# Two transformer layers with attention and top-k mixture-of-experts routing

A Trainium2 kernel in raw Bass, and a series of changes to it. Each change is traced through the code, then its result is given.

The kernel gives each engine its own instruction stream and orders the streams with semaphores. In the first stage PE transposes normalized tokens, projects queries, keys, values and gate scores, and walks a fixed `plan` of units in which "max" rows, "exp" score tiles, routing and expert work are interleaved. SP stores the three bf16 parts of the query and key projections to DRAM and reloads them as `qs` and `ks`, ACT takes roots and copies PSUM, DVE runs norms, row maxima and `route`, and pool masks the diagonal tiles and scatters token rows to the experts' buffer. Several SBUF and PSUM buffers are reused as views of one another, for example `wvg` over `xs` and `ps_t` over `ps_row`.

## The inputs

The reference program's inputs, by name, type and shape:

~~~text
L0_attn_hidden_states: float32 [1, 2048, 256]
L0_attn_w_qkv: float32 [768, 256]
L0_attn_w_o: float32 [256, 256]
L0_ffn_Wg: float32 [16, 256]
L0_ffn_balance_bias: float32 [16]
L0_ffn_W1: float32 [16, 256, 128]
L0_ffn_W2: float32 [16, 128, 256]
L1_attn_W: float32 [256, 768]
L1_attn_b: float32 [768]
L1_ffn_w_router: float32 [256, 16]
L1_ffn_we1: float32 [16, 256, 128]
L1_ffn_we3: float32 [16, 256, 128]
L1_ffn_we2: float32 [16, 128, 256]
L1_ffn_ws1: float32 [256, 512]
L1_ffn_ws3: float32 [256, 512]
L1_ffn_ws2: float32 [512, 256]
~~~

## The kernel

This version passes the check below. Parts that the changes do not touch are left out, as marked.

~~~python
from contextlib import ExitStack
import concourse.bass as bass
from concourse import mybir
ALU = mybir.AluOpType
ACT = mybir.ActivationFunctionType
F32 = mybir.dt.float32
BF16 = mybir.dt.bfloat16
I32 = mybir.dt.int32
U32 = mybir.dt.uint32
AX_X = mybir.AxisListType.X
P = 128
S = 2048
D = 256
T = S // P
KH = D // P
CH = 512
C = S // CH
TC = CH // P
NH = 16
HD = D // NH
HG = 4
NG = NH // HG
E = 16
HID = 128
HS = 512
TOP0, TOP1 = 2, 4
NT0 = S * TOP0 // P + E - 1
NT1 = S * TOP1 // P + E - 1
EPAD = 8
IN_RANGE = "the routing counts from zero and takes the minimum with E - 1"
EPS = 1e-5
NEG = -1e30
PARTS = 3
Q_PART = [0, 0, 0, 1, 1, 2]
K_PART = [0, 1, 2, 0, 1, 0]
TERMS = len(Q_PART)
KROWS = TERMS * HD
MDMA = PARTS
MROWS = KROWS + PARTS
class Steps:
    def __init__(self, eng, sem):
        self.eng, self.sem, self.n = eng, sem, 0
    def __call__(self, instruction):
        instruction.then_inc(self.sem, 1)
        self.n += 1
    def sync(self):
        self.eng.wait_ge(self.sem, self.n)
    def then(self, instruction):
        self(instruction)
        self.sync()
class Memory:
    def __init__(self, nc, ctx):
        self.nc, self.ctx = nc, ctx
    def sb(self, name, shape, dt=F32):
        return self.ctx.enter_context(self.nc.sbuf_tensor(name, shape, dt))
    def ps(self, name, shape, dt=F32):
        return self.ctx.enter_context(self.nc.psum_tensor(name, shape, dt))
    def sem(self, name):
        return self.ctx.enter_context(self.nc.semaphore(name))
    def scratch(self, name, shape, dt=F32):
        return self.nc.dram_tensor(name, shape, dt, kind="Internal").ap()
def inverse_deviation(dve, step, stat, c, std_wanted, std_ready):
    var, std, tmp = stat["var"], stat["std"], stat["tmp"]
    cs = slice(c * TC, (c + 1) * TC)
    dve.wait_ge(std_wanted, c + 1)
    dve.wait_ge(std_ready, c + 1)
    step.then(dve.reciprocal(std[:, cs], std[:, cs]))
    step.then(dve.tensor_tensor(tmp[:, cs], std[:, cs], std[:, cs], ALU.mult))
    step.then(dve.tensor_tensor(tmp[:, cs], tmp[:, cs], var[:, cs], ALU.mult))
    step.then(dve.tensor_scalar(tmp[:, cs], tmp[:, cs], -0.5, 1.5, ALU.mult, ALU.add))
    step.then(dve.tensor_tensor(std[:, cs], std[:, cs], tmp[:, cs], ALU.mult))
def normalized(dve, step, x, xn, stat, i):
    step(dve.tensor_scalar(xn[:, i, 0:D], x[:, i, :], stat["mv"][:, i, 0:1], stat["std"][:, i:i + 1],
                           ALU.subtract, ALU.mult))
def norm_stats(dve, step, x, stat, c, std_wanted):
    tiles = range(c * TC, (c + 1) * TC)
    for i in tiles:
        step(dve.bn_stats(stat["bn"][:, i, :], x[:, i, :]))
    step.sync()
    for i in tiles:
        step(dve.bn_aggr(stat["mv"][:, i, :], stat["bn"][:, i, :]))
    step.sync()
    dve.tensor_scalar(stat["var"][:, c * TC:(c + 1) * TC], stat["mv"][:, c * TC:(c + 1) * TC, 1], EPS, None,
                      ALU.add).then_inc(std_wanted, 1)
def norm_apply(dve, step, x, xn, stat, c, std_wanted, std_ready):
    inverse_deviation(dve, step, stat, c, std_wanted, std_ready)
    for i in range(c * TC, (c + 1) * TC):
        normalized(dve, step, x, xn, stat, i)
    step.sync()
def route(dve, step, r, scores, top, tiles, eps, factor, masks_ready, ranks_ready, ranks, slots_ready, ranks_read=None):
# ... lines 91 to 120 left out
    step(dve.scalar_tensor_tensor(r["weight"][:, :, 0:top], best[:, :, 0:top], factor,
                                  r["sum"][:, :].unsqueeze(2).to_broadcast([P, T, top]), ALU.mult, ALU.mult))
    if ranks_read is not None:
        yield "weights"
    dve.wait_ge(ranks_ready, ranks)
    count, before, total, rank = r["count"], r["before"], r["total"], r["ps_rank"]
    step.then(dve.tensor_copy(count[:, :, :], r["ps_count"].rearrange("p (i e) -> p e i", e=E)))
    if ranks_read is not None:
        dve.tensor_copy(r["rank"], r["ps_rank"]).then_inc(ranks_read[0], 1)
        dve.wait_ge(*ranks_read)
# ... lines 131 to 135 left out
    yield
    step.then(dve.tensor_scalar(total[:, :], before[:, :, T - 1], float(P - 1), None, ALU.add))
    yield
    step.then(dve.tensor_copy(r["total_i"][:, :], total[:, :]))
    yield
    step.then(dve.tensor_scalar(r["total_i"][:, :], r["total_i"][:, :], 7, None, ALU.arith_shift_right))
    yield
    step.then(dve.tensor_copy(total[:, :], r["total_i"][:, :]))
    yield
    step.then(dve.tensor_tensor_scan(r["end"][:, :], r["ones_e"][:, :], total[:, :], 0.0, ALU.mult, ALU.add))
    yield
    step.then(dve.tensor_tensor(total[:, :], r["end"][:, :], total[:, :], ALU.subtract))
    yield
    step.then(dve.tensor_scalar(total[:, :], total[:, :], float(P), None, ALU.mult))
    yield
    step.then(dve.tensor_tensor(before[:, :, :], before[:, :, :], count[:, :, :], ALU.subtract))
    yield
    step.then(dve.tensor_tensor(before[:, :, :], before[:, :, :],
                                total[:, :].unsqueeze(2).to_broadcast([P, E, T]), ALU.add))
    yield
    step.then(dve.tensor_tensor(count[:, :, :], rank.rearrange("p (i e) -> p e i", e=E),
                                before[:, :, :], ALU.add))
    yield
    for k in range(top):
        step.then(dve.tensor_tensor(r["any"][:, :, :], r["hot"][:, k, :, :],
                                    count[:, :, :].rearrange("p e i -> p i e"), ALU.mult))
        yield
        step.then(dve.tensor_reduce(r["slotf"][:, k, :], r["any"][:, :, :], AX_X, ALU.add))
        dve.tensor_copy(r["slot"][:, k, :], r["slotf"][:, k, :]).then_inc(slots_ready, 1)
        yield
    step.then(dve.tensor_tensor(r["ended"][:, 0:tiles, :], r["end"][0:1, :].unsqueeze(1).to_broadcast([1, tiles, E]),
                                r["iota_t"][0:1, 0:tiles].unsqueeze(2).to_broadcast([1, tiles, E]), ALU.is_le))
    yield
    step.then(dve.tensor_reduce(r["tilef"][:, 0:tiles], r["ended"][:, 0:tiles, :], AX_X, ALU.add))
    yield
    step.then(dve.tensor_scalar(r["tilef"][:, 0:tiles], r["tilef"][:, 0:tiles], float(E - 1), None, ALU.min))
    yield
    dve.tensor_copy(r["tile_e"][:, EPAD:EPAD + tiles], r["tilef"][:, 0:tiles]).then_inc(slots_ready, 1)
def route_ranks(pe, r, masks_ready):
    pe.wait_ge(masks_ready, 1)
    flat = r["any16"][:, :, :].rearrange("p i e -> p (i e)")
    pe.matmul(r["ps_rank"], r["before16"][:, :], flat, start=True, stop=True)
    return pe.matmul(r["ps_count"], r["ones16"][:, :], flat, start=True, stop=True)
PB = 4
def load_keys(eng, m, g, tokens, done):
    for t in range(TERMS):
        src = m.qk_parts[K_PART[t], D + g * HG * HD:D + (g + 1) * HG * HD, tokens]
        eng.dma_start(m.ks[g % 2][t * HD:(t + 1) * HD, :, tokens], src.rearrange("(h d) t -> d h t", d=HD)).then_inc(done, 16)
def load_queries(eng, m, g, c, done):
    for t in range(TERMS):
        src = m.qk_parts[Q_PART[t], g * HG * HD:(g + 1) * HG * HD, c * CH:(c + 1) * CH]
        eng.dma_start(m.qs[c][t * HD:(t + 1) * HD, :, :], src.rearrange("(h d) t -> d h t", d=HD)).then_inc(done, 16)
def load_first_group(eng, m, c):
    for n in range(4 * c, 4 * c + 4):
        eng.wait_ge(m.parts_out[n], 16)
    load_keys(eng, m, 0, slice(c * CH, (c + 1) * CH), m.first_in[c])
    load_queries(eng, m, 0, c, m.first_in[c])
CLEAR = 16
HEAD = 11
TURNED = 16
def clear(eng, m, buf, first, last, done):
    for at in range(first, last, CLEAR):
        n = min(CLEAR, last - at)
        eng.dma_start(buf.rearrange("(j p) d -> p j d", p=P)[:, at:at + n, :],
                      m.zeros[:, :].unsqueeze(1).to_broadcast([P, n, D])).then_inc(done, 16)
def common(nc, m):
    m.x = m.sb("x_res", [P, T, D])
    m.ident = m.sb("ident", [P, P])
    m.ident16 = m.sb("ident16", [P, P], BF16)
    m.ones_f = m.sb("ones_f", [P, P])
    m.ones16 = m.sb("ones16", [P, P], BF16)
    m.before_f = m.sb("before_f", [P, P])
    m.before16 = m.sb("before16", [P, P], BF16)
    m.mask_f = m.sb("mask_f", [P, P])
    m.mask16 = m.sb("mask16", [P, P], BF16)
    m.iota_i = m.sb("iota_i", [P, P], I32)
    m.iota_f = m.sb("iota_f", [P, P])
    m.within = m.sb("within", [P, E * T])
# ... lines 214 to 216 left out
    m.r = {
# ... lines 218 to 220 left out
        "count": m.sb("count", [P, E, T]), "before": m.sb("before", [P, E, T]), "total": m.sb("total", [P, E]),
        "total_i": m.sb("total_i", [P, E], I32), "end": m.sb("end", [P, E]),
        "slotf": m.sb("slotf", [P, TOP1, T]), "slot": m.sb("slot", [P, TOP1, T], U32),
        "ended": masks[0:1, :, :, :].rearrange("p k i e -> p (k i e)")[:, 0:NT1 * E].rearrange("p (t e) -> p t e", e=E),
        "tilef": m.sb("tilef", [1, NT1]), "tile_e": m.sb("tile_e", [1, EPAD + NT1 + 3 * EPAD], I32),
        "iota_e": m.iota_f[:, 0:E].unsqueeze(1), "iota_t": m.iota_f, "ones_e": m.ones_f[:, 0:E],
        "within": m.within, "before16": m.before16, "ones16": m.ones16,
    }
    m.xd0 = m.scratch("xd0", [NT0 * P, D])
    m.xd1 = m.scratch("xd1", [NT1 * P, D])
    m.yd0 = m.scratch("yd0", [NT0 * P, D])
    m.yd1 = m.scratch("yd1", [NT1 * P, D])
    m.qk_parts = m.scratch("qk_parts", [PARTS, 2 * D, S], BF16)
TURN_AHEAD = 5
RANKS_AT = 18
FIRST_ROWS = 10
LOAD_AHEAD = 4
ROW_COST, TURN_COST, EXP_COST = 0.1, 1.0, 0.2
def attention_plan():
    def exps(g, c):
        return [("exp", g, c, k, pair) for k in range(TC * (c + 1)) for pair in range(HG // 2)]
    def maxes(g, c):
        out = []
        for i in range(TC):
            for j in range(c):
                out += [("max", g, c, [(h, i, j, CH)]) for h in range(HG)]
            w = (i + 1) * P
            per = CH // w
            per = 4 if per >= 4 else 2 if per >= 2 else 1
            out += [("max", g, c, [(h, i, c, w) for h in range(h0, h0 + per)]) for h0 in range(0, HG, per)]
        return out
    pairs = [(g, c) for g in range(NG) for c in range(C)]
    exp_units = [u for p in pairs for u in exps(*p)]
    rows = []
    for n, pair in enumerate(pairs):
        mine = maxes(*pair)
        if n:
            mine.insert(min(4, len(mine)), ("turn", *pairs[n - 1]))
        rows += mine
    rows.append(("turn", *pairs[-1]))
    rows.insert(RANKS_AT, ("rank",))
    def row_cost(u):
        return TURN_COST if u[0] in ("turn", "rank") else ROW_COST + len(u[3]) * u[3][0][3] / CH
    def exp_cost(u):
        return EXP_COST + 2 * (1 - max(0, u[3] - TC * u[2]) * P / CH)
# ... lines 266 to 275 left out
    for at, u in enumerate(exp_units):
        for count, by in deadlines:
            if by <= at:
                while done < count:
                    plan.append(rows[done])
                    done += 1
        ahead = [(rows_upto[count] - rows_upto[done]) / (exps_upto[by] - exps_upto[at])
                 for count, by in deadlines if by > at and count > done]
        debt += max(ahead, default=0) * exp_cost(u)
        plan.append(u)
        while done < len(rows) and debt >= row_cost(rows[done]) / 2:
            if rows[done][0] == "max" and at < release.get(rows[done][1:3], 0):
                break
            debt -= row_cost(rows[done])
            plan.append(rows[done])
            done += 1
    return with_experts(plan)
DISPATCH_AT = 12
MOE_START = 48
MOE_SPACE = 4.25
SUM_SPACE = 3
def with_experts(plan):
    moe = {}
    for slot in range(NT0 + 3):
        for k, name in enumerate("xhgy"):
            if 0 <= slot - k < NT0:
                moe.setdefault(MOE_START + int(MOE_SPACE * slot) + k, []).append((name, slot - k))
    first_sum = max(moe) + 14
    for i in range(T):
        moe.setdefault(first_sum + SUM_SPACE * i, []).append(("sum", i))
    for i in range(T):
        moe.setdefault(first_sum + SUM_SPACE * (i - 2), []).append(("fetch", i))
    out, at = [], 0
    for u in plan:
        out.append(u)
        if u[0] == "exp":
            at += 1
            out += moe.pop(at, [])
    for at in sorted(moe):
        out += moe[at]
    return out
def stage_first(nc, m, a):
    plan = attention_plan()
    exps = [u for u in plan if u[0] == "exp"]
    rows = [u for u in plan if u[0] not in ("exp", "sum", "fetch")]
    turns = [u for u in plan if u[0] == "turn"]
    row_of = {u[0:2]: n for n, u in enumerate(rows) if u[0] in "xhgy"}
    rank_at = rows.index(("rank",))
    assert plan[TURNED - 1] == ("turn", 0, 0) and all(u[0] == "max" for u in plan[:TURNED - 1])
    with ExitStack() as ctx:
        l = Memory(nc, ctx)
        qs, ks = m.qs, m.ks
        NPB = 6
        probs = l.sb("probs", [P, NPB, 2, CH])
        part_max = [l.sb(f"part_max{b}", [P, HG, TC, C]) for b in range(2)]
        neg_max = l.sb("neg_max", [P, HG * TC])
        max_rest = l.sb("max_rest", [HG * TC, P])
        max_parts = [l.sb(f"max_parts{b}", [HG * TC, PARTS, P], BF16) for b in range(2)]
        XB = 4
        xs = l.sb("moe0_xs", [P, XB, D])
# ... lines 336 to 340 left out
        ys = l.sb("moe0_ys", [P, XB, D])
        yg = l.sb("moe0_yg", [P, 2, TOP0, D])
        ps_st = [l.ps(f"ps_st{b}", [P, 2, CH]) for b in range(2)]
        NSM = 3
        ps_row = [l.ps(f"ps_row{b}", [P, CH]) for b in range(NSM)]
        ps_o = l.ps("ps_o", [P, CH])
        wqk = ys[:, :, :].rearrange("p b d -> p (b d)").rearrange("p (k o) -> p k o", k=KH)
        wvg = xs[:, :, :].rearrange("p b d -> p (b d)")[:, 0:KH * (D + E)].rearrange("p (k o) -> p k o", k=KH)
        rest = yg[:, :, :, :].rearrange("p b k d -> p b (k d)")
        scores = h_tanh[:, :, :].rearrange("p b h -> p (b h)").rearrange("p (i e) -> p i e", e=E)
        bias = h_copy[:, 0, 0:E]
        xt = m.xt
        xn, stat = m.xn, m.stat
        split = probs[:, NPB // 2:NPB, :, :].rearrange("p b h t -> p (b h t)").bitcast(BF16).rearrange(
            "p (b r t) -> p b r t", b=PB, r=PARTS)
        ps_t = [ps_row[b][:, 0:D].rearrange("p (k t) -> p k t", k=KH) for b in range(2)]
        ps_qk = [ps_st[0][:, b, :] for b in range(2)]
        ps_v = [ps_st[1][:, b, 0:D + E] for b in range(2)]
        ranks_ps = ps_row[rank_at % NSM]
        r = dict(m.r)
        r["ps_rank"], r["ps_count"] = ranks_ps[:, 0:D], ranks_ps[:, D:2 * D]
        r["rank"] = m.r["any"].rearrange("p i e -> p (i e)")
        x_first = [l.sem(f"a_x_in{c}") for c in range(C)]
        w_in, vg_in, b_in = l.sem("a_w_in"), l.sem("a_vg_in"), l.sem("a_b_in")
        ones_in = [l.sem(f"a_ones_in{b}") for b in range(2)]
        std_wanted, std_ready = l.sem("a_std_wanted"), l.sem("a_std_ready")
        xn_ready, t_done, xt_ready = l.sem("a_xn_ready"), l.sem("a_t_done"), l.sem("a_xt_ready")
        qk_done, high_ready, rest_ready = l.sem("a_qk_done"), l.sem("a_high_ready"), l.sem("a_rest_ready")
        mid_ready, low_ready = l.sem("a_mid_ready"), l.sem("a_low_ready")
        v_done, v_copied = l.sem("a_v_done"), l.sem("a_v_copied")
        logit_ready, exp_ready = l.sem("a_logit_ready"), l.sem("a_exp_ready")
        masks_ready, slots_ready = l.sem("a_masks_ready"), l.sem("a_slots_ready")
        consts, consts16, zero_ready = l.sem("a_consts"), l.sem("a_consts16"), l.sem("a_zero_ready")
        k_in = [l.sem(f"b_k_in{b}") for b in range(2)]
        q_in = [l.sem(f"b_q_in{c}") for c in range(C)]
        rows_in = [l.sem(f"b_rows_in{b}") for b in range(2)]
        st_done, exp_done, pv_done = l.sem("b_st_done"), l.sem("b_exp_done"), l.sem("b_pv_done")
        o_copied = l.sem("b_o_copied")
        row_done, row_used = l.sem("b_row_done"), l.sem("b_row_used")
        neg_ready, parts_ready = l.sem("b_neg_ready"), l.sem("b_parts_ready")
# ... lines 381 to 389 left out
        def last_pv(g, c):
            return (max(n for n, u in enumerate(exps) if u[1:3] == (g, c)) + 1) // 2
        def masked_upto(at):
            return sum(u[3] >= TC * u[2] for u in exps[:at + 1])
        def used(n):
            return sum(u[0] != "h" for u in rows[:n + 1])
        @block.sync
        def _(sp):
            def rows_out(n, c):
                sp.wait_ge(parts_ready, n + 1)
                for r in range(PARTS):
                    sp.dma_start(qs[c][KROWS + r:KROWS + r + 1, :, :].rearrange("r h t -> r (h t)"),
                                 max_parts[n % 2][:, r, :]).then_inc(rows_in[n % 2], 16)
            for c in range(C):
                sp.dma_start(m.x[:, c * TC:(c + 1) * TC, :],
                             a["x"][0, c * CH:(c + 1) * CH, :].rearrange("(i p) d -> p i d", p=P)).then_inc(x_first[c], 16)
            sp.wait_ge(consts16, 1)
            sp.dma_start(ks[0][KROWS:MROWS, :, :].rearrange("r h (j t) -> r (h j) t", t=P),
                         m.ones16[0:PARTS, :].unsqueeze(1).to_broadcast([PARTS, HG * T, P])).then_inc(ones_in[0], 16)
            for n in range(4 * C):
                c, o = n // 4, n % 4
                sp.wait_ge(low_ready, n + 1)
                sp.dma_start(m.qk_parts[:, o * P:(o + 1) * P, c * CH:(c + 1) * CH].rearrange("r p t -> p r t"),
                             split[:, n % PB, :, :]).then_inc(m.parts_out[n], 16)
                if c > 0 and o == 1:
                    load_first_group(sp, m, c - 1)
                if n == 4 * C - 3:
                    rows_out(0, 0)
            load_first_group(sp, m, C - 1)
            sp.wait_ge(qk_done, 4 * C)
            sp.dma_start(ks[1][KROWS:MROWS, :, :].rearrange("r h (j t) -> r (h j) t", t=P),
                         m.ones16[0:PARTS, :].unsqueeze(1).to_broadcast([PARTS, HG * T, P])).then_inc(ones_in[1], 16)
            at_tile = 0
            for n, (_, g, c) in enumerate(turns):
                if n:
                    rows_out(n, c)
                if n == 1:
                    load_keys(sp, m, 1, slice(0, S), k_in[1])
                if c == 0 and g >= 1:
                    sp.wait_ge(pv_done, last_pv(g - 1, 3))
                    load_queries(sp, m, g, 3, q_in[3])
                if c == 2 and g + 1 < NG:
                    sp.wait_ge(pv_done, last_pv(g, 1))
                    load_queries(sp, m, g + 1, 0, q_in[0])
                    load_queries(sp, m, g + 1, 1, q_in[1])
                    if g >= 1:
                        load_keys(sp, m, g + 1, slice(0, S), k_in[(g + 1) % 2])
# ... lines 437 to 442 left out
            for b in range(2):
                sp.wait_ge(rows_in[b], 16 * MDMA * len(turns) // 2)
        @block.gpsimd
        def _(pool):
# ... lines 447 to 458 left out
            step(pool.affine_select(out=m.within[:, :].rearrange("p (e i) -> p e i", i=T),
                                    in_=m.ones_f[:, 0:1].unsqueeze(2).to_broadcast([P, E, T]),
                                    compare_op=ALU.is_gt, fill=0.0, base=0, pattern=[[0, E], [1, T]],
                                    channel_multiplier=0))
            step(pool.memset(m.r["tile_e"][:, :], 0))
            step.sync()
            step(pool.tensor_scalar(m.mask_f[:, :], m.before_f[:, :], NEG, None, ALU.mult))
            step(pool.memset(m.v_all[:, :, :, HD:HD + 1], 1.0))
            step.sync()
            pool.tensor_copy(m.iota_f[:, :], m.iota_i[:, :]).then_inc(consts, 1)
            pool.wait_ge(consts, 1)
            for n in range(4 * C):
                pool.wait_ge(mid_ready, n + 1)
                pool.tensor_tensor(split[:, n % PB, 2, :], rest[:, n % 2, :], split[:, n % PB, 1, :],
                                   ALU.subtract).then_inc(low_ready, 1)
            keep = pool.to_reg(0.0)
            rows_to_send = [(k, i) for k in range(TOP0) for i in range(T)]
            def load(j):
                if j < NT0:
                    if j >= XB:
                        pool.wait_ge(row_done, row_of["x", j - XB] + 1)
                    pool.dma_start(xs[:, j % XB, :], m.xd0[j * P:(j + 1) * P, :]).then_inc(x_in[j % XB], 16)
            at = 0
            for u in plan:
                if u[0] == "exp":
                    _, g, c, k, _ = u
                    sent = at - DISPATCH_AT
                    if sent == 0:
                        pool.wait_ge(m.cleared[0], 16 * -(-NT0 // CLEAR))
                    if 0 <= sent < len(rows_to_send):
                        choice, i = rows_to_send[sent]
                        if i == 0:
                            pool.wait_ge(slots_ready, choice + 1)
                        pool.indirect_dma_start(
                            out=m.xd0, out_offset=bass.IndirectOffsetOnAxis(m.r["slot"][:, choice, i:i + 1], 0),
                            in_=m.xn[:, i, :], in_offset=None).then_inc(dispatched, 16)
                    if sent == len(rows_to_send):
                        pool.wait_ge(dispatched, 16 * TOP0 * T)
                        for j in range(3):
                            load(j)
                    if k >= TC * c:
                        off = (k - TC * c) * P
                        pool.wait_ge(exp_done, at + 1)
                        corner = probs[:, at % NPB, :, off:off + P]
                        pool.affine_select(out=corner, in_=corner, compare_op=ALU.is_ge, fill=keep, base=0,
                                           pattern=[[0, 2], [1, P]], channel_multiplier=-1).then_inc(masked, 1)
                    at += 1
                elif u[0] == "x":
                    load(u[1] + 3)
                elif u[0] == "h":
                    j = u[1]
                    pool.wait_ge(h_used, j + 1)
                    step.then(pool.tensor_scalar(h_tanh[:, j % 2, :], h_tanh[:, j % 2, :], 1.0, None, ALU.add))
                    if j >= 2:
                        pool.wait_ge(row_done, row_of["g", j - 2] + 1)
# ... lines 514 to 519 left out
                elif u[0] == "fetch":
                    i = u[1]
                    if i == 0:
                        for b in range(XB):
                            pool.wait_ge(y_out[b], 16 * len(range(b, NT0, XB)))
                    if i >= 2:
                        pool.wait_ge(summed, (i - 1) * TOP0)
                    for k in range(TOP0):
                        pool.indirect_dma_start(out=yg[:, i % 2, k, :], out_offset=None, in_=m.yd0,
                                                in_offset=bass.IndirectOffsetOnAxis(m.r["slot"][:, k, i:i + 1], 0)
                                                ).then_inc(gathered[i % 2], 16)
        @block.scalar
        def _(act):
            def copy_output(at):
                g, c = exps[at][1:3]
                act.wait_ge(pv_done, (at + 1) // 2)
                act.copy(m.o_t[:, g, c * CH:(c + 1) * CH], ps_o[:, :]).then_inc(o_copied, 1)
            w_qkv = a["w_qkv_t"].rearrange("(k p) o -> p k o", p=P)
            act.dma_start(wvg[:, :, 0:D], w_qkv[:, :, 2 * D:3 * D]).then_inc(vg_in, 16)
            act.dma_start(wvg[:, :, D:D + E], a["wg_t"].rearrange("(k p) e -> p k e", p=P)).then_inc(vg_in, 16)
            act.dma_start(wqk, w_qkv[:, :, 0:2 * D]).then_inc(w_in, 16)
            act.dma_start(bias, a["balance_bias"].unsqueeze(0).to_broadcast([P, E])).then_inc(b_in, 16)
            def root(c):
                act.wait_ge(std_wanted, c + 1)
                act.activation(stat["std"][:, c * TC:(c + 1) * TC], stat["var"][:, c * TC:(c + 1) * TC],
                               ACT.Sqrt).then_inc(std_ready, 1)
            def turned_tokens(c):
                for i in range(c * TC, (c + 1) * TC):
                    act.wait_ge(t_done, i + 1)
                    act.copy(xt[:, :, i * P:(i + 1) * P], ps_t[i % 2]).then_inc(xt_ready, 1)
            def values_and_gate(c):
                for i in range(c * TC, (c + 1) * TC):
                    act.wait_ge(v_done, i + 1)
                    act.copy(m.v_all[:, i, :, 0:HD], ps_v[i % 2][:, 0:D].rearrange("p (h d) -> p h d", d=HD))
                    act.copy(scores[:, i, :], ps_v[i % 2][:, D:D + E]).then_inc(v_copied, 1)
            def high_and_mid(n):
                act.wait_ge(qk_done, n + 1)
                if n >= PB:
                    act.wait_ge(m.parts_out[n - PB], 16)
                act.copy(split[:, n % PB, 0, :], ps_qk[n % 2]).then_inc(high_ready, 1)
                act.wait_ge(rest_ready, n + 1)
                act.copy(split[:, n % PB, 1, :], rest[:, n % 2, :]).then_inc(mid_ready, 1)
# ... lines 562 to 611 left out
        def _(dve):
            step = Steps(dve, step_sem)
            turned, reduced, n = 0, 0, -1
            def rest_of(n):
                dve.wait_ge(high_ready, n + 1)
                if n >= 2:
                    dve.wait_ge(low_ready, n - 1)
                dve.tensor_tensor(rest[:, n % 2, :], ps_qk[n % 2], split[:, n % PB, 0, :],
                                  ALU.subtract).then_inc(rest_ready, 1)
            def first_norm(c):
                norm_apply(dve, step, m.x, xn, stat, c, std_wanted, std_ready)
                dve.sem_inc(xn_ready, 1)
            routing = route(dve, step, r, scores, TOP0, NT0, 1e-6, 0.5, masks_ready, row_done, rank_at + 1, slots_ready,
                            (row_used, used(rank_at)))
            def route_to(mark):
                while next(routing) != mark:
                    pass
            def before_plan():
# ... lines 630 to 635 left out
                step(dve.tensor_copy(m.mask16[:, :], m.mask_f[:, :]))
                dve.tensor_copy(m.ones16[:, :], m.ones_f[:, :]).then_inc(consts16, 1)
                dve.wait_ge(x_first[1], 16)
                norm_stats(dve, step, m.x, stat, 1, std_wanted)
                first_norm(1)
                for c in range(2, C):
# ... lines 642 to 645 left out
                    first_norm(c)
                dve.wait_ge(b_in, 16)
                dve.wait_ge(v_copied, T)
                dve.tensor_tensor(scores[:, :, :], scores[:, :, :], bias.unsqueeze(1).to_broadcast([P, T, E]),
# ... lines 650 to 671 left out
            for u in plan:
# ... lines 673 to 719 left out
                else:
# ... lines 721 to 724 left out
                    step.then(dve.tensor_copy(parts[:, 0, :], turned_ps))
                    dve.tensor_tensor(max_rest[:, :], turned_ps, parts[:, 0, :], ALU.subtract).then_inc(row_used, 1)
                    dve.wait_ge(row_used, used(n))
                    step.then(dve.tensor_copy(parts[:, 1, :], max_rest[:, :]))
                    dve.tensor_tensor(parts[:, 2, :], max_rest[:, :], parts[:, 1, :],
                                      ALU.subtract).then_inc(parts_ready, 1)
                    dve.wait_ge(parts_ready, turned + 1)
                    turned += 1
        @block.tensor
        def _(pe):
# ... lines 735 to 747 left out
            def values(half):
                at = state["pv"]
                _, g, c, k, _ = exps[at]
                off = max(0, k - TC * c) * P
                middle = off + (CH - off + P) // (2 * P) * P
                if half == 0:
                    pe.wait_ge(exp_done, at + 2)
                    if k >= TC * c:
                        pe.wait_ge(masked, masked_upto(at + 1))
                    if k == 0:
                        if at:
                            state["out"] += 1
                            pe.wait_ge(o_copied, state["out"])
                        pe.matmul(ps_o[:, :].rearrange("p (i t) -> p i t", t=P), m.zero16[:, :],
                                  m.ident16[:, :].unsqueeze(1).to_broadcast([P, TC, P]), start=True, stop=False)
                lo, hi = ((off, middle), (middle, CH))[half]
                for q in range(HG if lo < hi else 0):
                    mm = pe.matmul(ps_o[32 * q:32 * q + HD + 1, lo:hi], m.v_all[:, k, g * HG + q, :],
                                   probs[:, (at + q // 2) % NPB, q % 2, lo:hi], start=False,
                                   stop=(k == TC * (c + 1) - 1), tile_position=(0, 32 * q))
                    if half == 1 or middle == CH:
                        state["last"] = mm
                if half == 1:
                    state["last"].then_inc(pv_done, 1)
                    state["pv"] += 2
            def bank_free(n):
                if n < NSM:
                    return
                before = rows[n - NSM]
                if before[0] == "h":
                    pe.wait_ge(h_used, before[1] + 1)
                else:
                    pe.wait_ge(row_used, used(n - NSM))
            def turn_tokens(c):
                pe.wait_ge(xn_ready, c + 1)
                for i in range(c * TC, (c + 1) * TC):
                    if i >= 2:
                        pe.wait_ge(xt_ready, i - 1)
                    for k in range(KH):
                        mm = pe.transpose(ps_t[i % 2][:, k, :], xn[:, i, k * P:(k + 1) * P], m.ident[:, :])
                    mm.then_inc(t_done, 1)
            def project_values(c):
                for i in range(c * TC, (c + 1) * TC):
                    pe.wait_ge(xt_ready, i + 1)
                    if i >= 2:
                        pe.wait_ge(v_copied, i - 1)
                    for k in range(KH):
                        mm = pe.matmul(ps_v[i % 2], xt[:, k, i * P:(i + 1) * P], wvg[:, k, :],
                                       start=(k == 0), stop=(k == KH - 1))
                    mm.then_inc(v_done, 1)
            def project_block(n):
                if n >= 2:
                    pe.wait_ge(rest_ready, n - 1)
                c = n // 4
                for k in range(KH):
                    mm = pe.matmul(ps_qk[n % 2], wqk[:, k, (n % 4) * P:(n % 4 + 1) * P],
                                   xt[:, k, c * CH:(c + 1) * CH], start=(k == 0), stop=(k == KH - 1))
                mm.then_inc(qk_done, 1)
            pe.wait_ge(consts, 1)
            turn_tokens(0)
            pe.wait_ge(vg_in, 32)
            project_values(0)
            pe.wait_ge(w_in, 16)
            for n in range(0, 4):
                project_block(n)
# ... lines 813 to 821 left out
            for u in plan:
                if state["row"] == HEAD and state["exp"] == 0:
                    project_block(12)
                    project_block(13)
                if state["row"] == TURNED and state["exp"] == 0:
                    project_block(14)
                    project_block(15)
                if u[0] == "exp":
                    g, c, k, pair = u[1:]
                    n = state["exp"]
                    off = max(0, k - TC * c) * P
                    if (g, c) != state["chunk"]:
                        t = turn_of[(g, c)]
                        pe.wait_ge(rows_in[t % 2], 16 * MDMA * (t // 2 + 1))
                        if c == 0 and g < 2:
                            pe.wait_ge(ones_in[g], 16)
                        state["chunk"] = (g, c)
                    if n - state["pv"] > 3:
                        values(n % 2)
                    if n >= 2:
                        pe.wait_ge(exp_done, n - 1)
                    for h in range(2):
                        q = 2 * pair + h
                        mm = pe.matmul(ps_st[n % 2][:, h, off:CH], ks[g % 2][:, q, k * P:(k + 1) * P],
                                       qs[c][:, q, off:CH], start=True, stop=True)
                    mm.then_inc(st_done, 1)
                    state["exp"] += 1
                    continue
                if u[0] in ("sum", "fetch"):
                    continue
                n = state["row"]
                state["row"] += 1
                bank = ps_row[n % NSM]
                if u[0] == "max":
                    g, c, pieces = u[1:]
# ... lines 857 to 868 left out
                elif u[0] == "turn":
                    bank_free(n)
                    pe.wait_ge(neg_ready, state["turn"] + 1)
                    state["turn"] += 1
                    mm = pe.transpose(bank[0:HG * TC, 0:P], neg_max[:, :], m.ident[:, :])
                elif u[0] == "x":
                    j = u[1]
# ... lines 876 to 905 left out
            while state["pv"] < len(exps):
                values(0)
                values(1)
def rolled(eng, lag, tiles, unroll, tick, ahead=lambda j: None):
    start = -(-(lag + 2) // unroll) * unroll
    stop = start + (tiles - start) // unroll * unroll
# ... lines 912 to 923 left out
def stage_experts(nc, m, out):
    tiles, top, xd, yd = NT1, TOP1, m.xd1, m.yd1
    W1 = 2 * HID
    YG = 4
    OUT = 2
    U = 4
    BODY = 16
    with ExitStack() as ctx:
# ... lines 932 to 955 left out
        def there(j):
            return not isinstance(j, int) or 0 <= j < tiles
        def since(j, n):
            return not isinstance(j, int) or j >= n
        @block.sync
        def _(sp):
            def tick(j, u):
                if there(j):
                    if since(j, U):
                        sp.wait_ge(x_turned, j - (U - 1))
                    sp.dma_start(xs[:, u % U, :], xd[bass.ds(j * P, P), :]).then_inc(x_in[u % U], 16)
                k = j - 2 * U
                if there(k):
                    sp.wait_ge(y_copied, k + 1)
                    sp.dma_start(yd[bass.ds(k * P, P), :], ys[:, u % U, :]).then_inc(y_out[u % U], 16)
# ... lines 971 to 1031 left out
        def _(pool):
            for b in range(U):
                pool.wait_ge(y_out[b], 16 * len(range(b, tiles, U)))
            for i in range(T):
                if i >= YG:
                    pool.wait_ge(summed, (i - YG + 1) * top)
                for k in range(top):
                    pool.indirect_dma_start(out=yg[:, i % YG, k, :], out_offset=None, in_=yd,
                                            in_offset=bass.IndirectOffsetOnAxis(m.r["slot"][:, k, i:i + 1], 0)
                                            ).then_inc(gathered[i % YG], 16)
# ... lines 1042 to 1045 left out
            def load_experts(j):
                experts[:] = nc.values_load_multi_w_load_instructions(
                    m.r["tile_e"][0:1, bass.ds(j + (EPAD - U), U + BODY)], engines=[mybir.EngineType.PE], min_val=0,
                    max_val=E - 1, skip_runtime_bounds_check_because=IN_RANGE)[1]
# ... lines 1050 to 1095 left out
BEFORE_NORMS = 13
GRAM_FIRST = 8
def stage_second(nc, m, a):
    with ExitStack() as ctx:
        l = Memory(nc, ctx)
        DP = D + 1
# ... lines 1102 to 1152 left out
        def _(sp):
            sp.dma_start(wo[:, :, :], a["w_o_t"].rearrange("(k p) o -> p k o", p=P)).then_inc(wo_in, 16)
            sp.dma_start(w[:, :, :], a["w_attn"].rearrange("(k p) o -> p k o", p=P)).then_inc(w_in, 16)
            sp.dma_start(wr[:, :, :], a["w_router"].rearrange("(k p) e -> p k e", p=P)).then_inc(w_in, 16)
            sp.dma_start(bias[:, :], a["b_attn"].unsqueeze(0).to_broadcast([P, 3 * D])).then_inc(b_in, 16)
            sp.dma_start(ws1[:, :, :], a["ws1"].rearrange("(k p) o -> p k o", p=P)).then_inc(s_in, 16)
            sp.dma_start(ws3[:, :, :], a["ws3"].rearrange("(k p) o -> p k o", p=P)).then_inc(s_in, 16)
# ... lines 1160 to 1163 left out
        def _(pool):
            pool.memset(xn[:, :, D:DP], 1.0).then_inc(ones_ready, 1)
            pool.wait_ge(m.cleared[1], 16 * -(-NT1 // CLEAR))
            for k in range(TOP1):
                pool.wait_ge(slots_ready, k + 1)
                for i in range(T):
                    pool.indirect_dma_start(out=m.xd1, out_offset=bass.IndirectOffsetOnAxis(r["slot"][:, k, i:i + 1], 0),
                                            in_=xn[:, i, 0:D], in_offset=None).then_inc(dispatched, 16)
            pool.wait_ge(dispatched, 16 * TOP1 * T)
        @block.scalar
        def _(act):
            def root_of(c):
                act.wait_ge(std_wanted, c + 1)
                act.activation(stat["std"][:, c * TC:(c + 1) * TC], stat["var"][:, c * TC:(c + 1) * TC],
                               ACT.Sqrt).then_inc(std_ready, 1)
            def copy_turned(c, tiles):
                for i in tiles:
                    i += c * TC
                    act.wait_ge(t_done, i + 1)
                    act.copy(xt[:, :, i * P:(i + 1) * P],
                             ps_t[i % 2][:, 0:D].rearrange("p (k t) -> p k t", k=KH)).then_inc(xt_ready, 1)
            for i in range(T + 1):
                if i < T:
# ... lines 1187 to 1212 left out
        def _(dve):
# ... lines 1214 to 1254 left out
            dve.tensor_tensor(scores[:, :, :], ps_l[:, :, :], peak[:, :].unsqueeze(2).to_broadcast([P, T, E]),
                              ALU.subtract).then_inc(logit_ready, 1)
            dve.wait_ge(exp_ready, 1)
            step.then(dve.tensor_reduce(peak[:, :], scores[:, :, :], AX_X, ALU.add))
# ... lines 1259 to 1264 left out
            def gated(n):
                c, s = units[n]
                dve.wait_ge(gate_ready, n + 1)
                dve.wait_ge(b_done, n + 1)
                dve.tensor_tensor(hid[:, s, c * CH:(c + 1) * CH], ab[n % 2][1][:, :], gate[:, n % 2, :],
                                  ALU.mult).then_inc(hid_ready, 1)
# ... lines 1271 to 1273 left out
            for k in range(KH):
                dve.tensor_copy(sums[:, k, :], gram[:, k, D:DP].to_broadcast([P, P])).then_inc(gram_copied, 1)
            dve.wait_ge(b_in, 16)
            for k in range(KH):
                dve.wait_ge(gw_done, k + 1)
# ... lines 1279 to 1291 left out
            step.then(dve.tensor_tensor(kv[:, :], kv[:, :], t2[:, :], ALU.add))
            dve.tensor_tensor(kv[:, :], ps_o[:, 0, :], kv[:, :], ALU.add).then_inc(norms_read, 1)
            dve.wait_ge(norms_read, 1)
            dve.wait_ge(square_ready, 1)
# ... lines 1296 to 1311 left out
        def _(pe):
# ... lines 1313 to 1326 left out
            for i in range(T + 2):
# ... lines 1328 to 1343 left out
                if i >= 2:
# ... lines 1345 to 1354 left out
                    if (j + 1) % TC == 0 and j >= TC:
                        if j < 2 * TC:
                            pe.wait_ge(w_in, 32)
                            pe.wait_ge(ones_ready, 1)
                        turn_and_score(j // TC - 1)
# ... lines 1360 to 1391 left out
            for k in range(KH):
                pe.matmul(ps_ab[1][:, :], sums[:, k, :], w[:, k, 0:2 * D], start=(k == 0), stop=(k == KH - 1))
            pe.wait_ge(slots_ready, 1)
            for k in range(KH):
                pe.matmul(ps_o[:, 1, :], sums[:, k, :], w[:, k, 2 * D:3 * D], start=(k == 0), stop=(k == KH - 1))
# ... lines 1397 to 1441 left out
def kernel(L0_attn_hidden_states, L0_attn_w_qkv, L0_attn_w_o, L0_ffn_Wg, L0_ffn_balance_bias, L0_ffn_W1, L0_ffn_W2,
# ... lines 1443 to 1447 left out
    def experts_last(w):
        return w.transpose(1, 0, 2).reshape(w.shape[1], -1)
# ... lines 1450 to 1458 left out
    a = {name: nc.dram_tensor(f"in_{name}", v.shape, mybir.dt.from_np(v.dtype), kind="ExternalInput").ap()
         for name, v in arrays.items()}
    out = nc.dram_tensor("out", (1, S, D), F32, kind="ExternalOutput").ap()
# ... lines 1462 to 1465 left out
~~~

## The check

Each version is built for the chip and then run in the instruction-level simulator with its race detector on. The run must end, and the outputs must be finite and agree with the reference within bounds. A version can fail by a data race (a PSUM bank conflict among them), a semaphore race, a deadlock, NaN or inf, wrong values, a read of memory that it has not written, or a refusal by the build. The simulator fills memory that was never written with NaN and refuses most reads of bytes that still belong to an earlier tile.

## Change 1, to the kernel above

~~~diff
--- before.py
+++ after.py
@@ -492,7 +492,7 @@
                         pool.indirect_dma_start(
                             out=m.xd0, out_offset=bass.IndirectOffsetOnAxis(m.r["slot"][:, choice, i:i + 1], 0),
                             in_=m.xn[:, i, :], in_offset=None).then_inc(dispatched, 16)
-                    if sent == len(rows_to_send):
+                    if at == len(rows_to_send):
                         pool.wait_ge(dispatched, 16 * TOP0 * T)
                         for j in range(3):
                             load(j)
~~~

The change makes pool wait on `dispatched` and issue the first three `load` calls when `at`, instead of `sent`, equals `len(rows_to_send)`. Two things are to be checked: whether the first writes to `xs` come after the last reads of `wvg`, which shares its memory, and whether pool has issued all the scatters that the `dispatched` wait counts before it reaches that wait.

`wvg` is a view of `xs`, and `project_values` reads it. PE raises `v_done`, ACT copies the result and raises `v_copied`, and DVE issues `dve.wait_ge(v_copied, T)` before it applies `bias` to the `scores` that `route` takes. Pool passes `pool.wait_ge(slots_ready, choice + 1)` at `at` = 12 and 28, both ahead of 32, so the three loads follow the last read.

`len(rows_to_send)` is TOP0 * T = 32, while `sent` is `at` minus 12. At `at` = 32 pool has issued the scatters for `sent` 0 to 20, which are 21 scatters and 21 * 16 = 336 increments. The wait asks for 16 * 2 * 16 = 512. The 11 scatters that carry the other 176 stand behind the wait in pool's own queue.

By then pool has raised `masked` 16 times, eight in each of the first two chunks. PE's `values` for exp units 40 and 41 needs `masked_upto(41)` = 18, so PE stops as well, and neither engine can move again.

Verdict: it deadlocks.

Result: the version deadlocked.

~~~text
DeadlockException: Deadlock detected!
simulate(): machine quiescent with 40 timeline(s) still parked — deadlock:
  core 0 I-1579: parked on SemWait { wait: SyncWait { sync_type: semaphore, id: 159, ant_name: Some("b_st_done"), wait_mode: sem_ge_imm, wait_value: Some(45), wait_reg: None }, receive_overhead_ns: 4 }
  core 0 I-193: parked on SemWait { wait: SyncWait { sync_type: semaphore, id: 161, ant_name: Some("b_pv_done"), wait_mode: sem_ge_imm, wait_value: Some(24), wait_reg: None }, receive_overhead_ns: 0 }
  core 0 I-3344: parked on SemWait { wait: SyncWait { sync_type: semaphore, id: 163, ant_name: Some("b_row_done"), wait_mode: sem_ge_imm, wait_value: Some(153), wait_reg: None }, receive_overhead_ns: 11 }
[cut]
~~~

## Change 2, to the kernel above

~~~diff
--- before.py
+++ after.py
@@ -353,7 +353,7 @@
         xn, stat = m.xn, m.stat
         split = probs[:, NPB // 2:NPB, :, :].rearrange("p b h t -> p (b h t)").bitcast(BF16).rearrange(
             "p (b r t) -> p b r t", b=PB, r=PARTS)
-        ps_t = [ps_row[b][:, 0:D].rearrange("p (k t) -> p k t", k=KH) for b in range(2)]
+        ps_t = [ps_o[:, b * D:(b + 1) * D].rearrange("p (k t) -> p k t", k=KH) for b in range(2)]
         ps_qk = [ps_st[0][:, b, :] for b in range(2)]
         ps_v = [ps_st[1][:, b, 0:D + E] for b in range(2)]
         ranks_ps = ps_row[rank_at % NSM]
~~~

The change places the two `ps_t` transpose buffers in the two halves of `ps_o` instead of in `ps_row[0]` and `ps_row[1]`. Two things are to be checked: whether `pe.transpose` into one half and `act.copy` from the other never touch the PSUM bank of `ps_o` at once, and whether the first matmul of `values` into `ps_o` follows the last `act.copy` from `ps_t`.

`ps_o` is `[P, CH]` in fp32, so 512 * 4 = 2048 bytes per partition, which is exactly one PSUM bank. The two halves that `ps_t` names lie in that one bank, on all 128 partitions. In `turn_tokens` PE transposes tile 0 into half 0 and raises `t_done` to 1, and ACT's `act.wait_ge(t_done, i + 1)` lets `act.copy` read half 0. For tile 1 PE waits for no copy, because `pe.wait_ge(xt_ready, i - 1)` is issued only under `if i >= 2`. Its write to half 1 and ACT's read of half 0 are unordered.

The Trainium skill's page on PSUM rules out two engines on one bank and quadrant at the same time, disjoint columns included, and says that the hardware raises a collision instead of stalling.

The first `values` matmul waits for `masked`, which pool raises only after its `mid_ready` loop has reached 16, so all blocks projected from the copied `xt` precede it. That place holds, while the bank is already shared by a write and a read at tile 1.

Verdict: it fails with a data race.

Result: the version failed with a data race.

~~~text
PsumBankConflict: PSUM bank conflict (core 0): Activation READ(ps_o) and the earlier PE WRITE(ps_o) both use PSUM bank 7, partitions 0-31, and nothing orders them: the earlier instruction is PE instruction #4 and engine Activation is only synchronized with PE instructions through #2. Two engines may not access one 2048-byte PSUM bank within the same 32-partition quadrant at the same time, reads included and whether or not their bytes overlap (here partitions 0-127 on PE and 0-127 on Activation): the bank is one single-ported RAM per partition and the hardware does not arbitrate. On trn2 the NEFF runs to completion and NRT reports TRAINIUM_NC_ERROR_TYPE_PSUM_COLLISION (NRT_EXEC_COMPLETED_WITH_ERR, code 1004), a colliding read can return corrupted data and a colliding Activation or DVE write is mostly dropped; measured for every pairing of a PE write, an Activation read or write and a DVE read or write in one block, clean across quadrants and across banks. Order the two with a semaphore wait, or put them on different banks. (neuron-cc's scheduler fences such pairs, in a pass concourse does not run; Tile serializes the accesses to each PSUM bank.)
[cut]
~~~

## Change 3, to the kernel above

~~~diff
--- before.py
+++ after.py
@@ -290,10 +290,9 @@
             plan.append(rows[done])
             done += 1
     return with_experts(plan)
-DISPATCH_AT = 12
-MOE_START = 48
-MOE_SPACE = 4.25
-SUM_SPACE = 3
+MOE_START = 42
+MOE_SPACE = 4.5
+SUM_SPACE = 2
 def with_experts(plan):
     moe = {}
     for slot in range(NT0 + 3):
@@ -361,8 +360,7 @@
         r["ps_rank"], r["ps_count"] = ranks_ps[:, 0:D], ranks_ps[:, D:2 * D]
         r["rank"] = m.r["any"].rearrange("p i e -> p (i e)")
         x_first = [l.sem(f"a_x_in{c}") for c in range(C)]
-        w_in, vg_in, b_in = l.sem("a_w_in"), l.sem("a_vg_in"), l.sem("a_b_in")
-        ones_in = [l.sem(f"a_ones_in{b}") for b in range(2)]
+        w_in, vg_in, b_in, ones_in = l.sem("a_w_in"), l.sem("a_vg_in"), l.sem("a_b_in"), l.sem("a_ones_in")
         std_wanted, std_ready = l.sem("a_std_wanted"), l.sem("a_std_ready")
         xn_ready, t_done, xt_ready = l.sem("a_xn_ready"), l.sem("a_t_done"), l.sem("a_xt_ready")
         qk_done, high_ready, rest_ready = l.sem("a_qk_done"), l.sem("a_high_ready"), l.sem("a_rest_ready")
@@ -405,7 +403,7 @@
                              a["x"][0, c * CH:(c + 1) * CH, :].rearrange("(i p) d -> p i d", p=P)).then_inc(x_first[c], 16)
             sp.wait_ge(consts16, 1)
             sp.dma_start(ks[0][KROWS:MROWS, :, :].rearrange("r h (j t) -> r (h j) t", t=P),
-                         m.ones16[0:PARTS, :].unsqueeze(1).to_broadcast([PARTS, HG * T, P])).then_inc(ones_in[0], 16)
+                         m.ones16[0:PARTS, :].unsqueeze(1).to_broadcast([PARTS, HG * T, P])).then_inc(ones_in, 16)
             for n in range(4 * C):
                 c, o = n // 4, n % 4
                 sp.wait_ge(low_ready, n + 1)
@@ -418,7 +416,7 @@
             load_first_group(sp, m, C - 1)
             sp.wait_ge(qk_done, 4 * C)
             sp.dma_start(ks[1][KROWS:MROWS, :, :].rearrange("r h (j t) -> r (h j) t", t=P),
-                         m.ones16[0:PARTS, :].unsqueeze(1).to_broadcast([PARTS, HG * T, P])).then_inc(ones_in[1], 16)
+                         m.ones16[0:PARTS, :].unsqueeze(1).to_broadcast([PARTS, HG * T, P])).then_inc(ones_in, 16)
             at_tile = 0
             for n, (_, g, c) in enumerate(turns):
                 if n:
@@ -482,17 +480,16 @@
             for u in plan:
                 if u[0] == "exp":
                     _, g, c, k, _ = u
-                    sent = at - DISPATCH_AT
-                    if sent == 0:
+                    if at == 0:
                         pool.wait_ge(m.cleared[0], 16 * -(-NT0 // CLEAR))
-                    if 0 <= sent < len(rows_to_send):
-                        choice, i = rows_to_send[sent]
+                    if at < len(rows_to_send):
+                        choice, i = rows_to_send[at]
                         if i == 0:
                             pool.wait_ge(slots_ready, choice + 1)
                         pool.indirect_dma_start(
                             out=m.xd0, out_offset=bass.IndirectOffsetOnAxis(m.r["slot"][:, choice, i:i + 1], 0),
                             in_=m.xn[:, i, :], in_offset=None).then_inc(dispatched, 16)
-                    if sent == len(rows_to_send):
+                    if at == len(rows_to_send):
                         pool.wait_ge(dispatched, 16 * TOP0 * T)
                         for j in range(3):
                             load(j)
@@ -834,7 +831,7 @@
                         t = turn_of[(g, c)]
                         pe.wait_ge(rows_in[t % 2], 16 * MDMA * (t // 2 + 1))
                         if c == 0 and g < 2:
-                            pe.wait_ge(ones_in[g], 16)
+                            pe.wait_ge(ones_in, 16 * (g + 1))
                         state["chunk"] = (g, c)
                     if n - state["pv"] > 3:
                         values(n % 2)
~~~

The change starts pool's scatters at the first exp unit, retunes the `MOE_START`, `MOE_SPACE` and `SUM_SPACE` constants, and replaces the two `ones_in` semaphores by one. Two things are to be checked: whether `slots_ready` can reach pool's counts without `masked` increments pool still owes, and whether `ones_in` at 16 implies that the ones rows of `ks[0]` have fully landed.

Pool waits for `slots_ready` 1 at exp unit 0, ahead of its first `masked` increment. In the printed lines PE needs `masked` only in `values`, first called at exp unit 4 through `n - state["pv"] > 3`. A circle through this place can stop PE only there, and PE's first wait on `ones_in` stands earlier, ahead of the matmuls of exp unit 0.

SP raises `ones_in` by 16 for `ks[0]`, and by 16 again for `ks[1]` after `sp.wait_ge(qk_done, 4 * C)`. The sixteenth `qk_done` comes from `project_block(15)`, which PE issues at row 16 while `state["exp"]` is 0, so before `pe.wait_ge(ones_in, 16 * (g + 1))` for g = 0. No line between the two broadcasts waits on `ones_in` or for PE to pass its wait.

On a chip the rows of `ks[0]` would have landed: SP first awaits `parts_out` stores spread over all 16 engines, whose strongly ordered increments follow earlier writes, as the Trainium skill's DMA page states. The check's rule still breaks, because either broadcast's increment can meet the wait for 16.

Verdict: it fails with a semaphore race.

Result: the version failed with a semaphore race.

~~~text
SemaphoreRace: SP (I-159) increments semaphore 130:a_ones_in from 16 to 32 and is not ordered after PE (I-5384)'s wait for it >= 16, which can be met by SP (I-57) (incremented it to 16) and also by this update: on hardware the wait may pass after either.
~~~
